# A change to a kernel

A Trainium2 kernel in Tile for eight cores. Each change is traced through the code before it is run; then its result is given, and at the end why.

## The inputs

From the reference program:

~~~python
kernel_name = 'mk_early_fusion_d1_tok_img1024_r4_64d3b9'
~~~

The reference program's inputs, by name, type and shape, before any split over the cores:

~~~text
x: bfloat16 [8, 512, 256, 4]
txt: bfloat16 [8, 77, 256]
L0_tok_weight: bfloat16 [256, 4]
L0_tok_weighted_sum: bfloat16 [256, 256]
L0_attn_in_proj_weight: bfloat16 [768, 256]
L0_attn_in_proj_bias: bfloat16 [768]
L0_attn_logit_scale: bfloat16 [16, 1, 1]
L0_attn_head_scale: bfloat16 [16, 1, 1]
L0_attn_out_w: bfloat16 [256, 256]
L0_attn_out_b: bfloat16 [256]
L0_ffn_gamma1: bfloat16 [256]
L0_ffn_Wq: bfloat16 [256, 256]
L0_ffn_bq: bfloat16 [256]
L0_ffn_Wdown: bfloat16 [256, 64]
L0_ffn_bdown: bfloat16 [64]
L0_ffn_Wup: bfloat16 [64, 512]
L0_ffn_bup: bfloat16 [512]
L0_ffn_Wo: bfloat16 [256, 256]
L0_ffn_bo: bfloat16 [256]
L0_ffn_gamma2: bfloat16 [256]
L0_ffn_Wg: bfloat16 [256, 8]
L0_ffn_bg: bfloat16 [8]
L0_ffn_We: bfloat16 [8, 256, 256]
~~~

## The kernel

This version passes the check below.

~~~python
import math
import numpy as np
import ml_dtypes
import concourse.bass as bass
import concourse.tile as tile
from concourse import mybir
F32 = mybir.dt.float32
BF16 = mybir.dt.bfloat16
AF = mybir.ActivationFunctionType
OP = mybir.AluOpType
AX = mybir.AxisListType
NEG = -1.0e30
NT = 5
SKEW = 3
GROUPS = [list(range(8))]
def input_shard_spec():
    return {"x": (None, ("core_a", "core_b", "hbm"), None, None)}
def _const_table():
    t = np.zeros((128, 128 + 128 + 64 + 256), np.float32)
    t[:, 0:128] = np.eye(128)
    t[:, 128:256] = 1.0
    p = np.arange(128)
    n4 = (p % 32) // 8
    par = (p % 32) // 16
    for c in range(4):
        t[:, 256 + c] = (n4 == c) * 1.0
        t[:, 272 + c] = np.where(n4 == c, 0.0, NEG)
    for c in range(2):
        t[:, 288 + c] = (par == c) * 1.0
        t[:, 304 + c] = np.where(par == c, 0.0, NEG)
    for c in range(2):
        for h in range(16):
            t[h, 320 + c * 128:320 + (c + 1) * 128] = (h == c * 8 + p // 16) * 1.0
    return t.astype(ml_dtypes.bfloat16)
def kernel(tc, ins, outs):
    nc = tc.nc
    out = outs[0]
    x = ins["x"]
    txt = ins["txt"]
    from contextlib import ExitStack
    with ExitStack() as st:
        cp = st.enter_context(tc.tile_pool(name="consts", bufs=1))
        wk = st.enter_context(tc.tile_pool(name="work", bufs=3))
        ev = st.enter_context(tc.tile_pool(name="evd", bufs=1, space=bass.MemoryType.DRAM))
        dp = st.enter_context(tc.tile_pool(name="dram", bufs=5, space=bass.MemoryType.DRAM))
        pt = st.enter_context(tc.tile_pool(name="ptr", bufs=2, space=bass.MemoryType.PSUM))
        pm = st.enter_context(tc.tile_pool(name="pmm", bufs=3, space=bass.MemoryType.PSUM))
        ps = st.enter_context(tc.tile_pool(name="psc", bufs=2, space=bass.MemoryType.PSUM))
        pa = st.enter_context(tc.tile_pool(name="pav", bufs=1, space=bass.MemoryType.PSUM))
        def ct(shape, dt, name):
            return cp.tile(shape, dt, name=name)
        def wt(shape, dt, name, bufs=None):
            return wk.tile(shape, dt, name=name, tag=name)
        def psum_t():
            return pt.tile([128, 1024], BF16, name="trp", tag="trp")
        def psum_m():
            return pm.tile([128, 512], F32, name="mmp", tag="mmp")
        nc.scalar.preload_act_table_set("natural_log_exp_and_others")
        pid = nc.sync.partition_id()
        cst = ct([128, 576], BF16, "cst")
        ctab = nc.inline_tensor(_const_table(), name="ctab")
        nc.sync.dma_start(cst[:], ctab[:])
        ident = cst[:, 0:128]
        ones = cst[:, 128:256]
        ht = [ct([128, 256], BF16, "htxt")]
        nc.gpsimd.memset(ht[0][:], 0.0)
        start = nc.s_assert_within(pid * 10 - (pid // 7) * 3, 0, 67)
        nc.sync.dma_start(ht[0][0:80, :], txt[:, bass.ds(start, 10), :].rearrange("b n f -> n b f"))
        def rows128(name):
            return ins[name][:, :].rearrange("(c p) f -> p c f", p=128)
        def rowload(eng, dst, src):
            eng.dma_start(dst, src.rearrange("(a f) -> a f", a=1))
        def colload(eng, dst, src):
            eng.dma_start(dst, src.rearrange("(c p) -> p c", p=128))
        win_raw = ct([128, 6, 256], BF16, "win_raw")
        ws_raw = ct([128, 2, 256], BF16, "ws_raw")
        tw_raw = ct([128, 2, 4], BF16, "tw_raw")
        wout_raw = ct([128, 2, 256], BF16, "wout_raw")
        w2 = ct([128, 2, 768], BF16, "w2")
        wdown_raw = ct([128, 2, 64], BF16, "wdown_raw")
        wup_raw = ct([65, 512], BF16, "wup_raw")
        wo = ct([128, 2, 256], BF16, "wo")
        wg = ct([128, 2, 8], BF16, "wg")
        we = ct([128, 8, 2, 256], BF16, "we")
        brow = ct([128, 1288], BF16, "brow")
        obrow = ct([128, 512], BF16, "obrow")
        bvc = ct([128, 2], BF16, "bvc")
        bdown = ct([65, 1], BF16, "bdown")
        gam_raw = ct([128, 4], BF16, "gam_raw")
        ls_raw = ct([1, 16], BF16, "ls_raw")
        hs_col = ct([16, 1], BF16, "hs_col")
        xs = []
        for tt in range(4):
            xs.append(ct([128, 1024], BF16, f"x{tt}"))
        def xload(tt):
            nc.sync.dma_start(xs[tt][:], x[:, tt * 16:(tt + 1) * 16, :, :].rearrange("b n i d -> n b (i d)"))
        nc.gpsimd.memset(brow[:], 0.0)
        nc.gpsimd.memset(obrow[:], 0.0)
        nc.gpsimd.memset(bdown[:], 1.0)
        nc.scalar.dma_start(win_raw[:], rows128("L0_attn_in_proj_weight"))
        nc.scalar.dma_start(ws_raw[:], rows128("L0_tok_weighted_sum"))
        nc.scalar.dma_start(tw_raw[:], rows128("L0_tok_weight"))
        xload(0)
        rowload(nc.gpsimd, brow[0:1, 0:512], ins["L0_attn_in_proj_bias"][0:512])
        nc.gpsimd.dma_start(ls_raw[:], ins["L0_attn_logit_scale"][:, :, :].rearrange("h a b -> (a b) h"))
        nc.gpsimd.dma_start(hs_col[:], ins["L0_attn_head_scale"][:, :, :].rearrange("h a b -> h (a b)"))
        nc.sync.dma_start(wout_raw[:], rows128("L0_attn_out_w"))
        xload(1)
        rowload(nc.gpsimd, obrow[0:1, 0:256], ins["L0_attn_out_b"][:])
        colload(nc.gpsimd, bvc[:], ins["L0_attn_in_proj_bias"][512:768])
        nc.sync.dma_start(w2[:, :, 0:256], rows128("L0_ffn_Wq"))
        nc.sync.dma_start(wdown_raw[:], rows128("L0_ffn_Wdown"))
        nc.sync.dma_start(wup_raw[0:64, :], ins["L0_ffn_Wup"][:, :])
        nc.gpsimd.dma_start(bdown[0:64, :], ins["L0_ffn_bdown"][:].rearrange("(p a) -> p a", a=1))
        rowload(nc.gpsimd, wup_raw[64:65, :], ins["L0_ffn_bup"][:])
        rowload(nc.gpsimd, brow[0:1, 512:768], ins["L0_ffn_bq"][:])
        colload(nc.gpsimd, gam_raw[:, 0:2], ins["L0_ffn_gamma1"][:])
        xload(2)
        nc.sync.dma_start(wo[:], rows128("L0_ffn_Wo"))
        xload(3)
        nc.sync.dma_start(wg[:], rows128("L0_ffn_Wg"))
        nc.sync.dma_start(we[:], ins["L0_ffn_We"][:, :, :].rearrange("e (c p) f -> p e c f", p=128))
        colload(nc.gpsimd, gam_raw[:, 2:4], ins["L0_ffn_gamma2"][:])
        rowload(nc.gpsimd, brow[0:1, 1280:1288], ins["L0_ffn_bg"][:])
        rowload(nc.gpsimd, obrow[0:1, 256:512], ins["L0_ffn_bo"][:])
        gam = ct([128, 4], F32, "gam")
        kc = ct([128, 4], F32, "kc")
        nc.vector.memset(kc[:, 0:1], 1e-5)
        nc.vector.memset(kc[:, 1:2], 1e-11)
        nc.vector.memset(kc[:, 2:3], 1e-6)
        LN17 = 0.5 * 17.0 * math.log(2.0)
        lsadd = ct([128, 32], F32, "lsadd")
        hsT = ct([128, 2], F32, "hsT")
        def prep_ls():
            hb = psum_m()
            nc.tensor.matmul(hb[:, 0:16], lhsT=ones[0:1, :], rhs=ls_raw[0:1, :], start=True, stop=True)
            nc.vector.tensor_scalar(lsadd[:, 0:16], hb[:, 0:16], math.log(1.0 / 0.01), LN17, OP.min, OP.add)
            nc.gpsimd.memset(lsadd[:, 16:32], LN17)
            hb = psum_m()
            for c in range(2):
                nc.tensor.matmul(hb[:, c:c + 1], lhsT=cst[0:16, 320 + c * 128:320 + (c + 1) * 128], rhs=hs_col[:],
                                 start=True, stop=True)
            nc.vector.tensor_copy(hsT[:], hb[:, 0:2])
        winT = ct([128, 2, 768], BF16, "winT")
        for kk in range(2):
            tp = psum_t()
            for r in range(6):
                nc.tensor.transpose(tp[:, r * 128:(r + 1) * 128], win_raw[:, r, kk * 128:(kk + 1) * 128], ident)
            if kk == 0:
                nc.scalar.copy(winT[:, kk, :], tp[:, 0:768])
            else:
                nc.vector.tensor_copy(winT[:, kk, :], tp[:, 0:768])
        wtok = ct([128, 2, 4, 256], BF16, "wtok")
        def prep_tok():
            tw = ct([128, 2, 4], F32, "tw")
            nc.vector.tensor_copy(tw[:], tw_raw[:])
            diag = ct([128, 2, 4, 128], BF16, "diag")
            for oc in range(2):
                for d in range(4):
                    nc.vector.tensor_scalar(diag[:, oc, d, :], ident, tw[:, oc, d:d + 1], None, OP.mult)
            for ih in range(2):
                for oc in range(2):
                    mp = psum_m()
                    nc.tensor.matmul(mp[:], lhsT=ws_raw[:, oc, ih * 128:(ih + 1) * 128],
                                     rhs=diag[:, oc].rearrange("p d o -> p (d o)"), start=True, stop=True)
                    dst = wtok[:, ih, :, oc * 128:(oc + 1) * 128]
                    src = mp[:].rearrange("p (d o) -> p d o", d=4)
                    if oc == 0:
                        nc.scalar.copy(dst, src)
                    else:
                        nc.vector.tensor_copy(dst, src)
        woutT = ct([128, 2, 256], BF16, "woutT")
        obb = ct([128, 256], F32, "obb")
        def prep_out():
            tp = psum_t()
            for kk in range(2):
                for r in range(2):
                    nc.tensor.transpose(tp[:, kk * 256 + r * 128:kk * 256 + (r + 1) * 128],
                                        wout_raw[:, r, kk * 128:(kk + 1) * 128], ident)
            for kk in range(2):
                nc.scalar.activation(woutT[:, kk, :], tp[:, kk * 256:(kk + 1) * 256], AF.Copy, scale=hsT[:, kk:kk + 1])
            mp = psum_m()
            for kk in range(2):
                nc.tensor.matmul(mp[:, 0:256], lhsT=bvc[:, kk:kk + 1].to_broadcast([128, 128]), rhs=woutT[:, kk, :],
                                 start=kk == 0, stop=False)
            nc.tensor.matmul(mp[:, 0:256], lhsT=ones, rhs=obrow[:, 0:256], start=False, stop=True)
            nc.scalar.copy(obb[:], mp[:, 0:256])
        wup = ct([65, 2, 16, 16], BF16, "wup")
        wup2 = wup[:].rearrange("p t h d -> p (t h d)")
        bob = ct([128, 256], F32, "bob")
        def prep_kv():
            nc.gpsimd.tensor_copy(wup[:], wup_raw[:].rearrange("p (h t d) -> p t h d", t=2, d=16))
            nc.gpsimd.tensor_copy(gam[:, 0:2], gam_raw[:, 0:2])
            tp = psum_t()
            wdT = ct([64, 256], BF16, "wdT")
            for kk in range(2):
                nc.tensor.transpose(tp[0:64, kk * 128:(kk + 1) * 128], wdown_raw[:, kk, :], ident)
            nc.scalar.copy(wdT[:], tp[0:64, 0:256])
            for kk in range(2):
                mp = psum_m()
                nc.tensor.matmul(mp[:], lhsT=wdT[:, kk * 128:(kk + 1) * 128], rhs=wup2[0:64, :], start=True, stop=True)
                nc.scalar.copy(w2[:, kk, 256:768], mp[:])
            mp = psum_m()
            nc.tensor.matmul(mp[0:1, :], lhsT=bdown[:], rhs=wup2, start=True, stop=True)
            nc.scalar.copy(brow[0:1, 768:1280], mp[0:1, :])
        def prep_bo():
            mp = psum_m()
            nc.tensor.matmul(mp[:, 0:256], lhsT=ones, rhs=obrow[:, 256:512], start=True, stop=True)
            nc.scalar.copy(bob[:], mp[:, 0:256])
            nc.gpsimd.tensor_copy(gam[:, 2:4], gam_raw[:, 2:4])
        NB = 3
        qkp1, qkp2, vp1, vb2 = [], [], [], []
        for b in range(NB):
            t1 = ct([128, 32, 32], BF16, f"qkp1_{b}")
            nc.gpsimd.tensor_copy(t1[:, 0:16, 16:32], cst[:, 256:272].unsqueeze(1).to_broadcast([128, 16, 16]))
            nc.gpsimd.tensor_copy(t1[:, 16:32, 16:32], cst[:, 272:288].unsqueeze(1).to_broadcast([128, 16, 16]))
            qkp1.append(t1)
            t2 = ct([128, 32, 32], BF16, f"qkp2_{b}")
            nc.gpsimd.tensor_copy(t2[:, 0:16, 16:32], cst[:, 288:304].unsqueeze(1).to_broadcast([128, 16, 16]))
            nc.gpsimd.tensor_copy(t2[:, 16:32, 16:32], cst[:, 304:320].unsqueeze(1).to_broadcast([128, 16, 16]))
            qkp2.append(t2)
            t3 = ct([128, 16, 18], BF16, f"vp1_{b}")
            nc.gpsimd.memset(t3[:], 1.0)
            vp1.append(t3)
            t4 = ct([128, 16, 18], BF16, f"vb2_{b}")
            nc.gpsimd.memset(t4[:], 1.0)
            vb2.append(t4)
        def transpose256(src, dst, scale=None):
            tp = psum_t()
            for kk in range(2):
                nc.tensor.transpose(tp[:, kk * 128:(kk + 1) * 128], src[:, kk * 128:(kk + 1) * 128], ident)
            if scale is None:
                nc.scalar.copy(dst[:].rearrange("p c t -> p (c t)"), tp[:, 0:256])
            else:
                for kk in range(2):
                    nc.scalar.activation(dst[:, kk, :], tp[:, kk * 128:(kk + 1) * 128], AF.Copy,
                                         scale=scale[:, kk:kk + 1])
        def softmax_av(S, Vt, scale, name):
            mx = wt([128, 16], F32, name + "mx")
            S3 = S[:].rearrange("p (a m) -> p a m", a=16)
            nc.vector.reduce_max(mx[:], S3, axis=AX.X)
            sm = wt([128, 16, 32], F32, name + "sm")
            nc.vector.tensor_tensor(sm[:], S3, mx[:].unsqueeze(2).to_broadcast([128, 16, 32]), OP.subtract)
            p = wt([128, 16, 32], BF16, name + "p")
            nc.scalar.activation(p[:], sm[:], AF.Exp, scale=scale)
            pT = wt([128, 16, 32], BF16, name + "pT")
            nc.vector.transpose(pT[:].rearrange("p a m -> p (a m)"), p[:].rearrange("p a m -> p (a m)"))
            av = pa.tile([128, 512], F32, name="avp", tag="avp")
            av3 = av[:, 0:16 * 20].rearrange("p (a d) -> p a d", d=20)
            for a in range(16):
                for j in range(4):
                    sl = slice(32 * j, 32 * j + 32)
                    nc.tensor.matmul(av3[sl, a, 0:17], lhsT=pT[sl, a, :], rhs=Vt[sl, a, 0:17],
                                     start=True, stop=True)
            rec = wt([128, 16], F32, name + "rec")
            nc.vector.reciprocal(rec[:], av3[:, :, 16])
            o = wt([128, 16, 16], BF16, name + "o")
            nc.vector.tensor_tensor(o[:], av3[:, :, 0:16], rec[:].unsqueeze(2).to_broadcast([128, 16, 16]), OP.mult)
            return o
        def proj(lhs, rhs, bias, mp, lo, n):
            o = mp[:, lo:lo + n]
            if bias is not None:
                nc.tensor.matmul(o, lhsT=ones, rhs=bias, start=True, stop=False)
            for kk in range(2):
                nc.tensor.matmul(o, lhsT=lhs[:, kk, :], rhs=rhs(kk), start=bias is None and kk == 0, stop=kk == 1)
        def rstd_act(dst, var, bias, scale):
            nc.scalar.activation(dst, var, AF.Ln, bias=bias, scale=scale)
            nc.scalar.activation(dst, dst, AF.Exp, scale=-0.5)
        def run(t):
            b = t % NB
            if t == 0:
                hsb_t = ht[0]
                h = wt([128, 256], F32, "h")
                nc.vector.tensor_copy(h[:], ht[0][:])
                hin = h
            else:
                xr = xs[t - 1][:].rearrange("p (i d) -> p d i", d=4)
                tp = psum_t()
                xT = wt([128, 8, 128], BF16, "xT")
                for ih in range(2):
                    for d in range(4):
                        c = ih * 4 + d
                        nc.tensor.transpose(tp[:, c * 128:(c + 1) * 128], xr[:, d, ih * 128:(ih + 1) * 128], ident)
                nc.scalar.copy(xT[:, 0:4, :].rearrange("p c t -> p (c t)"), tp[:, 0:512])
                nc.vector.tensor_copy(xT[:, 4:8, :].rearrange("p c t -> p (c t)"), tp[:, 512:1024])
                hp = psum_m()
                for c in range(8):
                    nc.tensor.matmul(hp[:, 0:256], lhsT=xT[:, c, :], rhs=wtok[:, c // 4, c % 4, :],
                                     start=c == 0, stop=c == 7)
                h = wt([128, 256], F32, "h")
                nc.scalar.copy(h[:], hp[:, 0:256])
            yield
            bs = wt([128, 6], F32, "bs1")
            nc.vector.bn_stats(bs[:], h[:])
            mv = wt([128, 2], F32, "mv1")
            nc.vector.bn_aggr(mv[:], bs[:])
            rs = wt([128, 1], F32, "rs1")
            rstd_act(rs[:], mv[:, 1:2], kc[:, 0:1], 1.0)
            xn = wt([128, 256], BF16, "xn1")
            nc.vector.tensor_scalar(xn[:], h[:], mv[:, 0:1], rs[:], OP.subtract, OP.mult)
            xnT = wt([128, 2, 128], BF16, "xnT1")
            transpose256(xn, xnT)
            yield
            qk = psum_m()
            proj(xnT, lambda kk: winT[:, kk, 0:512], brow[:, 0:512], qk, 0, 512)
            vv = psum_m()
            proj(xnT, lambda kk: winT[:, kk, 512:768], None, vv, 0, 256)
            nc.scalar.copy(vp1[b][:, :, 0:16], vv[:, 0:256].rearrange("p (h d) -> p h d", d=16))
            yield
            sq = wt([128, 32, 16], F32, "sq")
            nc.scalar.activation(sq[:].rearrange("p h d -> p (h d)"), qk[:], AF.Square)
            ssq = wt([128, 32], F32, "ssq")
            nc.vector.reduce_sum(ssq[:], sq[:], axis=AX.X)
            nc.vector.tensor_scalar(ssq[:], ssq[:], 1e-24, None, OP.max)
            lnq = wt([128, 32], F32, "lnq")
            nc.scalar.activation(lnq[:], ssq[:], AF.Ln, scale=float(2 ** 17))
            nc.vector.scalar_tensor_tensor(lnq[:], lnq[:], -0.5, lsadd[:], OP.mult, OP.add)
            rn = wt([128, 32], F32, "rn")
            nc.scalar.activation(rn[:], lnq[:], AF.Exp)
            nc.vector.tensor_tensor(qkp1[b][:, :, 0:16], qk[:].rearrange("p (h d) -> p h d", d=16),
                                    rn[:].unsqueeze(2).to_broadcast([128, 32, 16]), OP.mult)
            qkT = wt([128, 32, 32], BF16, "qkT1")
            nc.vector.transpose(qkT[:].rearrange("p h t -> p (h t)"), qkp1[b][:].rearrange("p h c -> p (h c)"))
            yield
            S = ps.tile([128, 512], F32, name="sp", tag="sp")
            for hh in range(16):
                for j in range(4):
                    sl = slice(32 * j, 32 * j + 32)
                    nc.tensor.matmul(S[sl, hh * 32:(hh + 1) * 32], lhsT=qkT[sl, hh, :], rhs=qkT[sl, 16 + hh, :],
                                     start=True, stop=True)
            yield
            o1 = softmax_av(S, vp1[b], 1.0, "a1")
            yield
            hob = wt([128, 256], F32, "hob")
            nc.gpsimd.tensor_tensor(hob[:], h[:], obb[:], OP.add)
            oT = wt([128, 2, 128], BF16, "oT1")
            transpose256(o1[:].rearrange("p h d -> p (h d)"), oT)
            ap = psum_m()
            proj(oT, lambda kk: woutT[:, kk, :], None, ap, 0, 256)
            h2 = wt([128, 256], F32, "h2")
            nc.vector.tensor_tensor(h2[:], ap[:, 0:256], hob[:], OP.add)
            yield
            bs2 = wt([128, 6], F32, "bs2")
            nc.vector.bn_stats(bs2[:], h2[:])
            mv2 = wt([128, 2], F32, "mv2")
            nc.vector.bn_aggr(mv2[:], bs2[:])
            r2 = wt([128, 2], F32, "r2")
            nc.scalar.activation(r2[:, 0:1], mv2[:, 1:2], AF.Ln, bias=kc[:, 0:1])
            nc.scalar.activation(r2[:, 1:2], mv2[:, 1:2], AF.Ln, bias=kc[:, 1:2], scale=1.0 + 1e-6)
            nc.scalar.activation(r2[:], r2[:], AF.Exp, scale=-0.5)
            xf = wt([128, 256], F32, "xf")
            nc.gpsimd.tensor_scalar(xf[:], h2[:], mv2[:, 0:1], r2[:, 0:1], OP.subtract, OP.mult)
            nc.gpsimd.tensor_tensor(xf[:], xf[:], bob[:], OP.add)
            h1 = wt([128, 256], BF16, "h1")
            nc.vector.tensor_scalar(h1[:], h2[:], mv2[:, 0:1], r2[:, 1:2], OP.subtract, OP.mult)
            yield
            h1T = wt([128, 2, 128], BF16, "h1T")
            transpose256(h1, h1T, gam[:, 0:2])
            qk2 = psum_m()
            proj(h1T, lambda kk: w2[:, kk, 0:512], brow[:, 512:1024], qk2, 0, 512)
            v2 = psum_m()
            proj(h1T, lambda kk: w2[:, kk, 512:768], brow[:, 1024:1280], v2, 0, 256)
            nc.scalar.copy(qkp2[b][:, :, 0:16], qk2[:].rearrange("p (h d) -> p h d", d=16))
            v2s = wt([128, 256], BF16, "v2s")
            nc.scalar.copy(v2s[:], v2[:, 0:256])
            vd = dp.tile([16, 8, 256], BF16, name="vd", tag="vd")
            nc.sync.dma_start(vd[:].rearrange("i q f -> q i f"), v2s[:])
            nc.sync.dma_start(vb2[b][:, :, 0:16], vd[:].rearrange("i q (g d) -> (q g) i d", d=16))
            yield
            qkT2 = wt([128, 2, 16, 2, 16], BF16, "qkT2")
            for s_ in range(2):
                nc.vector.transpose(qkT2[:, s_].rearrange("p i t h -> p h t i"),
                                    qkp2[b][:, s_ * 16:(s_ + 1) * 16, :])
            S2 = ps.tile([128, 512], F32, name="sp", tag="sp")
            for i in range(16):
                for j in range(4):
                    sl = slice(32 * j, 32 * j + 32)
                    nc.tensor.matmul(S2[sl, i * 32:(i + 1) * 32], lhsT=qkT2[sl, 0, i].rearrange("p t h -> p (t h)"),
                                     rhs=qkT2[sl, 1, i].rearrange("p t h -> p (t h)"), start=True, stop=True)
            yield
            o2 = softmax_av(S2, vb2[b], 0.25, "a2")
            yield
            o2r = wt([128, 256], BF16, "o2r")
            od = dp.tile([16, 8, 256], BF16, name="od", tag="od")
            nc.sync.dma_start(od[:].rearrange("i q (g d) -> (q g) i d", d=16), o2[:])
            nc.sync.dma_start(o2r[:], od[:].rearrange("i q f -> q i f"))
            yield
            o2T = wt([128, 2, 128], BF16, "o2T")
            transpose256(o2r, o2T)
            wp = psum_m()
            proj(o2T, lambda kk: wo[:, kk, :], None, wp, 0, 256)
            x2 = wt([128, 256], F32, "x2")
            nc.vector.tensor_tensor(x2[:], wp[:, 0:256], xf[:], OP.add)
            yield
            sq2 = wt([128, 256], F32, "sq2")
            ss2 = wt([128, 1], F32, "ss2")
            nc.scalar.activation(sq2[:], x2[:], AF.Square, accum_out=ss2[:])
            r3 = wt([128, 1], F32, "r3")
            rstd_act(r3[:], ss2[:], kc[:, 2:3], 1.0 / 256.0)
            h3 = wt([128, 256], BF16, "h3")
            nc.vector.tensor_scalar(h3[:], x2[:], r3[:], None, OP.mult)
            yield
            h3T = wt([128, 2, 128], BF16, "h3T")
            transpose256(h3, h3T, gam[:, 2:4])
            gp = psum_m()
            proj(h3T, lambda kk: wg[:, kk, :], brow[:, 1280:1288], gp, 0, 8)
            gm = wt([128, 1], F32, "gm")
            nc.vector.reduce_max(gm[:], gp[:, 0:8], axis=AX.X, negate=True)
            ge = wt([128, 8], F32, "ge")
            gs = wt([128, 1], F32, "gs")
            nc.scalar.activation(ge[:], gp[:, 0:8], AF.Exp, bias=gm[:], accum_out=gs[:])
            gr = wt([128, 1], F32, "gr")
            nc.vector.reciprocal(gr[:], gs[:])
            gt = wt([128, 8], BF16, "gt")
            nc.vector.tensor_scalar(gt[:], ge[:], gr[:], None, OP.mult)
            yield
            gb = wt([128, 8, 128], BF16, "gb")
            for half in range(2):
                gbp = psum_m()
                for e4 in range(4):
                    e = half * 4 + e4
                    nc.tensor.matmul(gbp[:, e4 * 128:(e4 + 1) * 128], lhsT=gt[:, e:e + 1].to_broadcast([128, 128]),
                                     rhs=ident, start=True, stop=True)
                nc.scalar.copy(gb[:, half * 4:half * 4 + 4, :].rearrange("p e t -> p (e t)"), gbp[:])
            hg = wt([128, 2, 8, 128], BF16, "hg")
            for kk in range(2):
                eng = (nc.vector, nc.gpsimd)[kk]
                eng.tensor_tensor(hg[:, kk], gb[:], h3T[:, kk:kk + 1, :].to_broadcast([128, 8, 128]), OP.mult)
            base = wt([128, 256], F32, "base")
            nc.gpsimd.tensor_tensor(base[:], h2[:], x2[:], OP.add)
            yield
            mo = psum_m()
            for kk in range(2):
                for e in range(8):
                    nc.tensor.matmul(mo[:, 0:256], lhsT=hg[:, kk, e, :], rhs=we[:, e, kk, :],
                                     start=e == 0 and kk == 0, stop=e == 7 and kk == 1)
            res = wt([128, 256], BF16, "res")
            nc.vector.tensor_tensor(res[:], mo[:, 0:256], base[:], OP.add)
            yield
            np_ = 16 if t > 0 else 10
            every = ev.tile([8, 8, np_, 256], BF16, name=f"every{t}")
            with tc.collective(replica_groups=GROUPS, shared_outs=[every[:]], sems=1) as cc:
                (recv,) = cc.sems
                inc = cc.remote_dma_broadcast_einops(every[:], res[0:np_ * 8, :], remote_sem=recv,
                                                     repeat="R (n b) f -> S b R n f", sizes={"b": 8})
                cc.wait_inc(recv, inc, acquire=[every[:]])
            if t > 0:
                o4 = out[:, 0:512, :].rearrange("b (r m) f -> b r m f", r=8)[:, :, (t - 1) * 16:t * 16, :]
                nc.sync.dma_start(o4.rearrange("b r m f -> b r (m f)"), every[:].rearrange("b r n f -> b r (n f)"))
            else:
                o4 = out[:, 512:582, :].rearrange("b (r m) f -> b r (m f)", r=7)
                nc.sync.dma_start(o4, every[:, 0:7].rearrange("b r n f -> b r (n f)"))
                nc.sync.dma_start(out[:, 582:589, :], every[:, 7, 3:10, :])
        gens = [run(t) for t in range(NT)]
        preps = {(0, 0): [prep_ls], (0, 2): [prep_tok], (0, 5): [prep_out], (0, 7): [prep_kv, prep_bo]}
        NS = 18
        order = sorted([(s_ + SKEW * t, t, s_) for t in range(NT) for s_ in range(NS)])
        for _, t, s_ in order:
            for f in preps.get((t, s_), []):
                f()
            next(gens[t], None)
~~~

## The check

Each version is built for the chip and then run in the instruction-level simulator with its race detector on. The run must end, and the outputs must be finite and agree with the reference within bounds. A version can fail by a data race, a semaphore race, a deadlock, NaN or inf, wrong values, a read of memory that it has not written, or a refusal by the build. The simulator fills memory that was never written with NaN and refuses most reads of bytes that still belong to an earlier tile. Tile gives a tile its slot at its first write; tiles of one tag take their slots in the order in which the code first writes them, while other ready work may be reordered; a deadlock over slots is found when the kernel is built. The race detector takes semaphore waits and drains, with what follows from them, as order. Queue order serves between TensorE's matmuls and transposes, except in the row-tile case below; on another engine it does not order a compute instruction's write after an earlier compute instruction's read, whatever the distance. It also counts as data races, when nothing orders them, two engines on one PSUM bank and 32-partition quadrant, reads included; two matmuls from different row tiles of one tiling mode into one bank and quadrant; and two Pool instructions in which different Q7 cores both read or both write the same 16 partitions, the cores being counted from each operand's start partition. A wait on an engine's compute instruction covers its earlier compute instructions. Most reads of SBUF or PSUM bytes last written under another tensor's name are refused, padding included.

## Change 1, to the kernel above

~~~diff
--- before.py
+++ after.py
@@ -11,7 +11,9 @@
 AX = mybir.AxisListType
 NEG = -1.0e30
 NT = 5
-SKEW = 3
+SKEW = 1
+TAGS = {"a1sm": "sm", "a2sm": "sm", "a1p": "p", "a2p": "p", "a1pT": "pT", "a2pT": "pT", "qkT1": "qkT", "qkT2": "qkT"}
+BUFS = {"sm": 3, "p": 3, "pT": 4, "qkT": 4, "hg": 2, "gb": 3, "xT": 3, "sq": 3, "sq2": 2}
 GROUPS = [list(range(8))]
 def input_shard_spec():
     return {"x": (None, ("core_a", "core_b", "hbm"), None, None)}
@@ -50,7 +52,8 @@
         def ct(shape, dt, name):
             return cp.tile(shape, dt, name=name)
         def wt(shape, dt, name, bufs=None):
-            return wk.tile(shape, dt, name=name, tag=name)
+            tag = TAGS.get(name, name)
+            return wk.tile(shape, dt, name=name, tag=tag, bufs=BUFS.get(tag, 5))
         def psum_t():
             return pt.tile([128, 1024], BF16, name="trp", tag="trp")
         def psum_m():
@@ -208,7 +211,7 @@
             nc.tensor.matmul(mp[:, 0:256], lhsT=ones, rhs=obrow[:, 256:512], start=True, stop=True)
             nc.scalar.copy(bob[:], mp[:, 0:256])
             nc.gpsimd.tensor_copy(gam[:, 2:4], gam_raw[:, 2:4])
-        NB = 3
+        NB = 5
         qkp1, qkp2, vp1, vb2 = [], [], [], []
         for b in range(NB):
             t1 = ct([128, 32, 32], BF16, f"qkp1_{b}")
~~~

### Trace

1. Hunks in order.
 - `SKEW` goes from 3 to 1, which alters the trace order of all stages and of the prep functions.
 - `TAGS` merges four pairs of work names into the tags sm, p, pT and qkT.
 - `BUFS` gives slot counts for nine tags.
 - `wt` passes `bufs=BUFS.get(tag, 5)`, so all other work tags go from 3 slots to 5.
 - `NB` goes from 3 to 5: five sets of `qkp1`, `qkp2`, `vp1`, `vb2`, indexed by `b = t % NB`.

2. Space. Constants sum to about 46 KB of large tiles. The five persistent sets add 5 × (2048 + 2048 + 576 + 576) = 26,240 bytes, giving roughly 73 KB with small tiles. Five-slot work tags hold about 6144 + 6656 bytes of large tiles per slot; with padded small ones this is about 69 KB. The `BUFS` tags hold 6144 + 3072 + 4096 + 8192 + 8192 + 6144 + 6144 + 6144 + 2048 = 50,176 bytes. The total lies near 192 KB, under the roughly 208 KiB the Trainium skill (SBUF) gives as usable. The margin exceeds 5 KiB.

3. Merged tags. Shapes: `a1sm` and `a2sm` are both [128,16,32] F32; the `p` and `pT` pairs are BF16 of 1024 bytes; `qkT1` [128,32,32] and `qkT2` [128,2,16,2,16] are both 2048 bytes. The sm, p and pT tiles begin and end inside one call of `softmax_av`, so no two calls hold a slot across a yield. `qkT1` spans stages 3 and 4; `qkT2` lives only in stage 9. Four slots suffice.

4. PSUM slots. Only `qk` (stage 2 to 3) crosses a yield in tag mmp. At one step, tile t-1 runs stage 3 before tile t runs stage 2, because the sort key is `(s_ + SKEW * t, t, s_)`. So one `qk` is held and the two other slots cycle. For tag sp, S (4 to 5) and S2 (9 to 10) can both be carried over; at step 10, t=0 runs stage 10 and frees its S2, t=1 runs stage 9 and takes one, t=5 does not exist, and t=4 runs stage 6. At step 9, t=0 stage 9 takes S2 while the S of t=3, taken at step 8, was first... t=4 stage 5 and t=5 stage 4 would be later. Order at step 9: t=0 stage 9 writes S2_0; t=4 stage 5 reads S_4, which was written at step 8. Held at that point: S_4 and S2_0, two slots of two. Both free without a third. This closes by the count.

5. Work slots with two: `hg` is written in stage 15 and read in stage 16; t's stage 16 precedes t+1's stage 15 in one step. `sq2` lives in stage 13 only. Both close.

6. Do the preps still precede their first readers? `preps` is keyed by tile 0: prep_ls before (0,0), prep_tok before (0,2), prep_out before (0,5), prep_kv and prep_bo before (0,7).
 - `lsadd` is first read in (0,3), step 3; written at step 0. Fine.
 - `woutT` and `obb` are first read in (0,6); written at step 5. Fine.
 - `w2`, `bob`, `gam` are first read in (0,7) and (0,8); written just before (0,7). Fine.
 - `wtok` is not read by t=0, since `if t == 0` copies `ht[0]`. Its first reader is tile 1, stage 0: `rhs=wtok[:, c // 4, c % 4, :]`.

7. The order by hand with SKEW = 1: step 0 is (t0,s0); step 1 is (t0,s1), (t1,s0); step 2 is (t0,s2), (t1,s1), (t2,s0). So (t1,s0) is traced at step 1, and `prep_tok` only at step 2. With SKEW = 3, (t1,s0) fell on step 3, after it. Now the eight matmuls of tile 1 into `hp` read `wtok` before any instruction has written it. The only writers are `nc.scalar.copy(dst, src)` and `nc.vector.tensor_copy(dst, src)` in `prep_tok`.

8. Does anything else reverse this? Dependencies are tracked from access history in traced order, so the later copies become writes after the read; they cannot feed it. `wtok` is a bufs=1 constant with no memset. Tile 2's stage 0 at step 2 follows `prep_tok` and is fine.

9. Weighing. Space, tags and PSUM slots close; the failure is the read of `wtok` before its first write, certain on every schedule. It should be met as a read of unwritten memory; if the read merely returns fill, NaN would spread through `h` of tile 1. A builder stop over a tile without a slot is the lesser alternative.

Verdict before the run: it reads memory that it has not written, or goes out of bounds (chance of passing: 3 in 100).

### Result

The version read memory that it had not written, or went out of bounds.

~~~text
concourse.bass_interp.WorkerFailure: Worker process crashed during simulation: 1 (exit code 1), 2 (exit code 1), 3 (exit code 1), 4 (exit code 1), 5 (exit code 1), 6 (exit code 1), 7 (exit code 1), 8 (exit code 1)
Worker 1 raised RuntimeError: Attempt to read data for sbuf tensor wtok_221 (id: 34) accessed memory that's uninitialized
(The other workers' errors are in this exception's `raised`, and on stderr.)
~~~

## Trying a fix

Step 7 found this fault. The message's `wtok_221` is the `wtok` constant that tile 1's stage 0 multiplies by, one step before `prep_tok` fills it. The repair tried here traces `prep_tok` earlier; key (0, 1) precedes (1, 0) and keeps `SKEW = 1`.

~~~diff
--- before.py
+++ after.py
@@ -456,5 +456,5 @@
                 nc.sync.dma_start(out[:, 582:589, :], every[:, 7, 3:10, :])
         gens = [run(t) for t in range(NT)]
-        preps = {(0, 0): [prep_ls], (0, 2): [prep_tok], (0, 5): [prep_out], (0, 7): [prep_kv, prep_bo]}
+        preps = {(0, 0): [prep_ls], (0, 1): [prep_tok], (0, 5): [prep_out], (0, 7): [prep_kv, prep_bo]}
         NS = 18
         order = sorted([(s_ + SKEW * t, t, s_) for t in range(NT) for s_ in range(NS)])
~~~

At step 1 the sort gives (t0, s1) and then (t1, s0), so all four copies into `wtok` are traced before its first reader. The four `mmp` tiles of `prep_tok` are evacuated one by one while no `qk` is held. No space is added, and the failing version already reached the simulator. The other preps precede their readers. What remains is a race or wrong value later in the tighter interleaving that the early stop hid, which seems unlikely. Chance of passing: 91 in 100.

The patched version passed the check.

The pass confirms that the early read of `wtok` was the only fault that the check met: no race, slot deadlock or wrong value showed behind it, though the patched version was not run on a chip. The patch cures the fault. It gives up nothing of the change: only the place at which `prep_tok` is traced moves. The slot counts and `NB = 5` passed only together; no run tested them alone.

## Why change 1 failed

A setup step feeds a reader only if it is traced before that reader, since Tile takes dependencies from the traced order. This follows from the sort in the code and from the refusal in the message. In the passing kernel `SKEW = 3` protected the same `preps` table.

A chip would be harmed as well: tile 1's projection would use whatever the SBUF held, since by the code's own order no weights are there yet. This was not run.

The trace in hindsight. Step 7 decided it, with step 6 finding that tile 1 is the first reader. Step 4 has one false remark. "the S of t=3, taken at step 8" is wrong: stage 4 of tile 3 falls on step 7, and the S taken on step 8 is tile 4's. The step also speaks of a stage 4 of t=5, which never runs: `NT = 5` gives tiles 0 to 4 only, and the step itself notes that t=5 does not exist. The count of two held sp slots, S_4 and S2_0, still stands at step 9. The patched version keeps the slot counts and merged tags and passes, so the build and the simulator accept the space and the slots as they stand together.

To carry over. When a change reduces the skew of a software pipeline, recompute the step of each one-off setup keyed to tile 0 against the first stage of any later tile that reads its result, not only against tile 0's own stages.
